# Layer 1 expert gating on the vector engine and the order of the vector engine's tile pipeline stages

A Trainium2 kernel in raw Bass, reviewed for correctness before it was run.

## The reference

~~~python
import numpy as np
import jax
import jax.numpy as jnp
def _softmax(x, axis=-1):
    return jax.nn.softmax(x, axis=axis)
def _gelu(x):
    return jax.nn.gelu(x, approximate=True)
def _silu(x):
    return jax.nn.silu(x)
def _sigmoid(x):
    return jax.nn.sigmoid(x)
def _layernorm(x, axis=-1, eps=1e-05):
    m = jnp.mean(x, axis=axis, keepdims=True)
    v = jnp.var(x, axis=axis, keepdims=True)
    return (x - m) / jnp.sqrt(v + eps)
def _scatter_add(tgt, idx, src, axis=0):
    return tgt.at[idx].add(src)
def _segment_sum(src, seg, n):
    return jax.ops.segment_sum(src, seg, n)
kernel_name = 'mk_recurrent_d2_jaxref_r8_f7e1cc'
def setup_inputs(seed: int=0):
    np.random.seed(seed)
    _w = jnp.asarray
    def _L0_attn_setup():
        import jax, jax.numpy as jnp
        import numpy as np
        D_MODEL = 256
        N_HEADS = 16
        HEAD_DIM = D_MODEL // N_HEADS
        BATCH = 2
        SEQ = 256
        def apply_rope(x):
            b, h, t, d = x.shape
            half = d // 2
            pos = jnp.arange(t, dtype=x.dtype)[:, None]
            inv_freq = 1.0 / 10000.0 ** (jnp.arange(half, dtype=x.dtype) / half)
            angles = pos * inv_freq[None, :]
            sin = jnp.sin(angles)[None, None]
            cos = jnp.cos(angles)[None, None]
            x1, x2 = (x[..., :half], x[..., half:])
            return jnp.concatenate([x1 * cos - x2 * sin, x1 * sin + x2 * cos], axis=-1)
        key = jax.random.key(seed)
        ks = jax.random.split(key, 5)
        scale = 1.0 / np.sqrt(D_MODEL)
        x = jax.random.normal(ks[0], (BATCH, SEQ, D_MODEL), dtype=jnp.float32)
        Wq = jax.random.normal(ks[1], (D_MODEL, D_MODEL), dtype=jnp.float32) * scale
        Wk = jax.random.normal(ks[2], (D_MODEL, D_MODEL), dtype=jnp.float32) * scale
        Wv = jax.random.normal(ks[3], (D_MODEL, D_MODEL), dtype=jnp.float32) * scale
        Wo = jax.random.normal(ks[4], (D_MODEL, D_MODEL), dtype=jnp.float32) * scale
        return {'x': x, 'Wq': Wq, 'Wk': Wk, 'Wv': Wv, 'Wo': Wo}
    _L0_attn_in = _L0_attn_setup()
    def _L0_ffn_setup():
        import jax, jax.numpy as jnp
        import numpy as np
        ALPHA = 1.702
        LIMIT = 7.0
        TOP_K = 4
        B, S, H = (1, 128, 256)
        E, D = (16, 256)
        key = jax.random.key(seed)
        ks = jax.random.split(key, 7)
        s = 0.02
        return {'hidden_states': jax.random.normal(ks[0], (B, S, H), dtype=jnp.float32), 'router_weight': jax.random.normal(ks[1], (E, H), dtype=jnp.float32) * s, 'router_bias': jax.random.normal(ks[2], (E,), dtype=jnp.float32) * s, 'gate_up_proj': jax.random.normal(ks[3], (E, H, 2 * D), dtype=jnp.float32) * s, 'gate_up_proj_bias': jax.random.normal(ks[4], (E, 2 * D), dtype=jnp.float32) * s, 'down_proj': jax.random.normal(ks[5], (E, D, H), dtype=jnp.float32) * s, 'down_proj_bias': jax.random.normal(ks[6], (E, H), dtype=jnp.float32) * s}
    _L0_ffn_in = _L0_ffn_setup()
    def _L1_attn_setup():
        import jax, jax.numpy as jnp
        import numpy as np
        B, N, E = (4, 512, 256)
        H_DIM = 256
        HEADS = 16
        DH = H_DIM // HEADS
        LN_EPS = 1e-05
        def _heads(t):
            b, n, _ = t.shape
            return t.reshape(b, n, HEADS, DH).transpose(0, 2, 1, 3)
        def _layernorm(x, g, b):
            mu = jnp.mean(x, axis=-1, keepdims=True)
            var = jnp.mean(jnp.square(x - mu), axis=-1, keepdims=True)
            return (x - mu) * jax.lax.rsqrt(var + LN_EPS) * g + b
        key = jax.random.key(seed)
        ks = jax.random.split(key, 10)
        s = 1.0 / np.sqrt(E)
        so = 1.0 / np.sqrt(H_DIM)
        return {'x': jax.random.normal(ks[0], (B, N, E), jnp.float32), 'Wqk': jax.random.normal(ks[1], (E, H_DIM), jnp.float32) * s, 'bqk': jnp.zeros((H_DIM,), jnp.float32), 'Wv': jax.random.normal(ks[2], (E, H_DIM), jnp.float32) * s, 'bv': jnp.zeros((H_DIM,), jnp.float32), 'Wu': jax.random.normal(ks[3], (E, H_DIM), jnp.float32) * s, 'bu': jnp.zeros((H_DIM,), jnp.float32), 'Wo': jax.random.normal(ks[4], (H_DIM, E), jnp.float32) * so, 'bo': jnp.zeros((E,), jnp.float32), 'ln_g': jnp.ones((H_DIM,), jnp.float32), 'ln_b': jnp.zeros((H_DIM,), jnp.float32)}
    _L1_attn_in = _L1_attn_setup()
    def _L1_ffn_setup():
        import jax, jax.numpy as jnp
        import numpy as np
        B, S, H = (1, 128, 256)
        E = 32
        K = 4
        I = 96
        SI = 512
        WSCALE = 0.02
        key = jax.random.key(seed)
        ks = jax.random.split(key, 8)
        inp = {'hidden_states': jax.random.normal(ks[0], (B, S, H), jnp.float32), 'router_w': jax.random.normal(ks[1], (H, E), jnp.float32) * WSCALE, 'w_gate': jax.random.normal(ks[2], (E, H, I), jnp.float32) * WSCALE, 'w_up': jax.random.normal(ks[3], (E, H, I), jnp.float32) * WSCALE, 'w_down': jax.random.normal(ks[4], (E, I, H), jnp.float32) * WSCALE, 'ws_gate': jax.random.normal(ks[5], (H, SI), jnp.float32) * WSCALE, 'ws_up': jax.random.normal(ks[6], (H, SI), jnp.float32) * WSCALE, 'ws_down': jax.random.normal(ks[7], (SI, H), jnp.float32) * WSCALE}
        return inp
    _L1_ffn_in = _L1_ffn_setup()
    _d = {'L0_attn_x': _L0_attn_in['x'], 'L0_attn_Wq': _L0_attn_in['Wq'], 'L0_attn_Wk': _L0_attn_in['Wk'], 'L0_attn_Wv': _L0_attn_in['Wv'], 'L0_attn_Wo': _L0_attn_in['Wo'], 'L0_ffn_router_weight': _L0_ffn_in['router_weight'], 'L0_ffn_router_bias': _L0_ffn_in['router_bias'], 'L0_ffn_gate_up_proj': _L0_ffn_in['gate_up_proj'], 'L0_ffn_gate_up_proj_bias': _L0_ffn_in['gate_up_proj_bias'], 'L0_ffn_down_proj': _L0_ffn_in['down_proj'], 'L0_ffn_down_proj_bias': _L0_ffn_in['down_proj_bias'], 'L1_attn_Wqk': _L1_attn_in['Wqk'], 'L1_attn_bqk': _L1_attn_in['bqk'], 'L1_attn_Wv': _L1_attn_in['Wv'], 'L1_attn_bv': _L1_attn_in['bv'], 'L1_attn_Wu': _L1_attn_in['Wu'], 'L1_attn_bu': _L1_attn_in['bu'], 'L1_attn_Wo': _L1_attn_in['Wo'], 'L1_attn_bo': _L1_attn_in['bo'], 'L1_attn_ln_g': _L1_attn_in['ln_g'], 'L1_attn_ln_b': _L1_attn_in['ln_b'], 'L1_ffn_router_w': _L1_ffn_in['router_w'], 'L1_ffn_w_gate': _L1_ffn_in['w_gate'], 'L1_ffn_w_up': _L1_ffn_in['w_up'], 'L1_ffn_w_down': _L1_ffn_in['w_down'], 'L1_ffn_ws_gate': _L1_ffn_in['ws_gate'], 'L1_ffn_ws_up': _L1_ffn_in['ws_up'], 'L1_ffn_ws_down': _L1_ffn_in['ws_down']}
    _x0 = _d['L0_attn_x']
    _d['L0_attn_x'] = jax.random.normal(jax.random.fold_in(jax.random.key(seed), 1), (4, 256, 256), dtype=_x0.dtype)
    del _x0
    return _d
def reference(L0_attn_x, L0_attn_Wq, L0_attn_Wk, L0_attn_Wv, L0_attn_Wo, L0_ffn_router_weight, L0_ffn_router_bias, L0_ffn_gate_up_proj, L0_ffn_gate_up_proj_bias, L0_ffn_down_proj, L0_ffn_down_proj_bias, L1_attn_Wqk, L1_attn_bqk, L1_attn_Wv, L1_attn_bv, L1_attn_Wu, L1_attn_bu, L1_attn_Wo, L1_attn_bo, L1_attn_ln_g, L1_attn_ln_b, L1_ffn_router_w, L1_ffn_w_gate, L1_ffn_w_up, L1_ffn_w_down, L1_ffn_ws_gate, L1_ffn_ws_up, L1_ffn_ws_down):
    def _L0_attn_ref(x, Wq, Wk, Wv, Wo):
        import jax, jax.numpy as jnp
        import numpy as np
        D_MODEL = 256
        N_HEADS = 16
        HEAD_DIM = D_MODEL // N_HEADS
        BATCH = 2
        SEQ = 256
        def apply_rope(x):
            b, h, t, d = x.shape
            half = d // 2
            pos = jnp.arange(t, dtype=x.dtype)[:, None]
            inv_freq = 1.0 / 10000.0 ** (jnp.arange(half, dtype=x.dtype) / half)
            angles = pos * inv_freq[None, :]
            sin = jnp.sin(angles)[None, None]
            cos = jnp.cos(angles)[None, None]
            x1, x2 = (x[..., :half], x[..., half:])
            return jnp.concatenate([x1 * cos - x2 * sin, x1 * sin + x2 * cos], axis=-1)
        b, t, _ = x.shape
        def proj(W):
            y = jnp.einsum('btd,ed->bte', x, W)
            return y.reshape(b, t, N_HEADS, HEAD_DIM).transpose(0, 2, 1, 3)
        q = apply_rope(proj(Wq))
        k = apply_rope(proj(Wk))
        v = proj(Wv)
        scores = jnp.einsum('bhqd,bhkd->bhqk', q, k) / np.sqrt(HEAD_DIM)
        causal = jnp.tril(jnp.ones((t, t), dtype=bool))
        scores = jnp.where(causal[None, None], scores, -jnp.inf)
        attn = jax.nn.softmax(scores, axis=-1)
        out = jnp.einsum('bhqk,bhkd->bhqd', attn, v)
        out = out.transpose(0, 2, 1, 3).reshape(b, t, D_MODEL)
        return jnp.einsum('btd,ed->bte', out, Wo)
    def _L0_ffn_ref(hidden_states, router_weight, router_bias, gate_up_proj, gate_up_proj_bias, down_proj, down_proj_bias):
        import jax, jax.numpy as jnp
        import numpy as np
        ALPHA = 1.702
        LIMIT = 7.0
        TOP_K = 4
        B, S, H = (1, 128, 256)
        E, D = (16, 256)
        batch, seq, hdim = hidden_states.shape
        x = hidden_states.reshape(-1, hdim)
        T = x.shape[0]
        logits = x @ router_weight.T + router_bias
        top_val, top_idx = jax.lax.top_k(logits, TOP_K)
        top_val = jax.nn.softmax(top_val, axis=-1)
        router_scores = jnp.zeros_like(logits).at[jnp.arange(T)[:, None], top_idx].set(top_val)
        gate_up = jnp.einsum('th,ehd->etd', x, gate_up_proj) + gate_up_proj_bias[:, None, :]
        gate = gate_up[..., ::2]
        up = gate_up[..., 1::2]
        gate = jnp.minimum(gate, LIMIT)
        up = jnp.clip(up, -LIMIT, LIMIT)
        glu = gate * jax.nn.sigmoid(gate * ALPHA)
        out = jnp.einsum('etd,edh->eth', (up + 1.0) * glu, down_proj) + down_proj_bias[:, None, :]
        out = out * router_scores.T[:, :, None]
        out = out.sum(axis=0)
        return out.reshape(batch, seq, hdim)
    def _L1_attn_ref(x, Wqk, bqk, Wv, bv, Wu, bu, Wo, bo, ln_g, ln_b):
        import jax, jax.numpy as jnp
        import numpy as np
        B, N, E = (4, 512, 256)
        H_DIM = 256
        HEADS = 16
        DH = H_DIM // HEADS
        LN_EPS = 1e-05
        def _heads(t):
            b, n, _ = t.shape
            return t.reshape(b, n, HEADS, DH).transpose(0, 2, 1, 3)
        def _layernorm(x, g, b):
            mu = jnp.mean(x, axis=-1, keepdims=True)
            var = jnp.mean(jnp.square(x - mu), axis=-1, keepdims=True)
            return (x - mu) * jax.lax.rsqrt(var + LN_EPS) * g + b
        q = x @ Wqk + bqk
        k = x @ Wqk + bqk
        v = jax.nn.silu(x @ Wv + bv)
        u = jax.nn.silu(x @ Wu + bu)
        q = jax.nn.elu(_heads(q))
        kh = jax.nn.elu(_heads(k))
        vh = _heads(v)
        kv = jnp.einsum('bhnd,bhne->bhde', kh, vh)
        out = jnp.einsum('bhnd,bhde->bhne', q, kv)
        out = out.transpose(0, 2, 1, 3).reshape(x.shape[0], x.shape[1], H_DIM)
        out = _layernorm(out, ln_g, ln_b)
        out = u * out
        return out @ Wo + bo
    def _L1_ffn_ref(hidden_states, router_w, w_gate, w_up, w_down, ws_gate, ws_up, ws_down):
        import jax, jax.numpy as jnp
        import numpy as np
        B, S, H = (1, 128, 256)
        E = 32
        K = 4
        I = 96
        SI = 512
        WSCALE = 0.02
        b, s, h = hidden_states.shape
        x = hidden_states.reshape(-1, h)
        T = x.shape[0]
        shared = jax.nn.silu(x @ ws_gate) * (x @ ws_up) @ ws_down
        logits = x @ router_w
        probs = jax.nn.softmax(logits.astype(jnp.float32), axis=-1)
        topw, topi = jax.lax.top_k(probs, K)
        topw = topw / jnp.sum(topw, axis=-1, keepdims=True)
        topw = topw.astype(hidden_states.dtype)
        combine = jnp.zeros((T, E), hidden_states.dtype).at[jnp.arange(T)[:, None], topi].add(topw)
        g = jnp.einsum('th,ehi->eti', x, w_gate)
        u = jnp.einsum('th,ehi->eti', x, w_up)
        hmid = jax.nn.silu(g) * u
        routed = jnp.einsum('eti,te,eih->th', hmid, combine, w_down)
        return (shared + routed).reshape(b, s, h)
    x = L0_attn_x
    xn = _layernorm(x, axis=-1)
    s = _L0_attn_ref(xn, L0_attn_Wq, L0_attn_Wk, L0_attn_Wv, L0_attn_Wo)
    g = _silu(_L0_ffn_ref(xn, L0_ffn_router_weight, L0_ffn_router_bias, L0_ffn_gate_up_proj, L0_ffn_gate_up_proj_bias, L0_ffn_down_proj, L0_ffn_down_proj_bias))
    x = x + s * g
    xn = _layernorm(x, axis=-1)
    s = _L1_attn_ref(xn, L1_attn_Wqk, L1_attn_bqk, L1_attn_Wv, L1_attn_bv, L1_attn_Wu, L1_attn_bu, L1_attn_Wo, L1_attn_bo, L1_attn_ln_g, L1_attn_ln_b)
    g = _silu(_L1_ffn_ref(xn, L1_ffn_router_w, L1_ffn_w_gate, L1_ffn_w_up, L1_ffn_w_down, L1_ffn_ws_gate, L1_ffn_ws_up, L1_ffn_ws_down))
    x = x + s * g
    return x
_drawn_inputs = setup_inputs
def setup_inputs(seed=0):
    import zlib
    import numpy as np
    out = dict(_drawn_inputs(seed))
    spreads = {'L1_attn_bqk': (0.0, 0.8),
     'L1_attn_bv': (0.0, 0.8),
     'L1_attn_bu': (0.0, 0.8),
     'L1_attn_bo': (0.0, 0.8),
     'L1_attn_ln_g': (1.0, 0.6),
     'L1_attn_ln_b': (0.0, 0.8)}
    factors = {'L0_attn_Wq': 8.0,
     'L0_attn_Wk': 8.0,
     'L0_attn_Wv': 8.0,
     'L0_attn_Wo': 8.0,
     'L0_ffn_router_weight': 8.0,
     'L0_ffn_router_bias': 8.0,
     'L0_ffn_gate_up_proj': 8.0,
     'L0_ffn_gate_up_proj_bias': 8.0,
     'L0_ffn_down_proj': 8.0,
     'L0_ffn_down_proj_bias': 8.0,
     'L1_attn_Wqk': 7.711,
     'L1_attn_Wv': 8.0,
     'L1_attn_Wu': 7.894,
     'L1_attn_Wo': 7.315,
     'L1_ffn_router_w': 8.0,
     'L1_ffn_w_gate': 8.0,
     'L1_ffn_w_up': 8.0,
     'L1_ffn_w_down': 8.0,
     'L1_ffn_ws_gate': 7.484,
     'L1_ffn_ws_up': 7.381,
     'L1_ffn_ws_down': 7.391}
    for name, (base, spread) in spreads.items():
        noise = np.random.default_rng([zlib.crc32(name.encode()), seed]).standard_normal(out[name].shape)
        drawn = base * np.exp(spread * noise) if base else spread * noise
        out[name] = jnp.asarray(drawn.astype(out[name].dtype))
    for name, factor in factors.items():
        out[name] = (out[name] * factor).astype(out[name].dtype)
    return out
~~~

## The kernel before

This version passed the check below.

Parts that the change does not touch are left out, as marked.

~~~python
import concourse.bass as bass
from concourse import mybir
from contextlib import ExitStack
P = 128
D = 256
KD = D // P
TOK = 1024
NTT = TOK // P
TOPK = 4
HEADS, DH = 16, 16
BATCH, SEQ = 4, 256
HALF = 8
MASKED = 1.0e30
E0, F0 = 16, 256
E1, F1 = 32, 96
SH = 512
LIMIT, ALPHA = 7.0, 1.702
EPS = 1e-5
def tiles_needed(experts):
    n = TOK * TOPK // P + experts - 1
    return -(-n // 4) * 4
NT0, NT1 = tiles_needed(E0), tiles_needed(E1)
C_ID, C_IOTA, C_TOK, C_MASK, C_TRI, C_BD, C_COS, C_SIN, C_PMOD, C_END = (
    0, 128, 256, 264, 392, 520, 648, 712, 776, 777)
def constants():
    import numpy as np
    c = np.zeros((P, C_END), np.float32)
    p, f = np.arange(P)[:, None], np.arange(P)[None, :]
    c[:, C_ID:C_ID + P] = p == f
    c[:, C_IOTA:C_IOTA + P] = f
    c[:, C_TOK:C_TOK + NTT] = p + P * np.arange(NTT)[None, :]
    c[:, C_MASK:C_MASK + P] = np.where(f > p, MASKED, 0.0)
    c[:, C_TRI:C_TRI + P] = p < f
# ... lines 34 to 36 left out
    for t in range(SEQ // P):
        ang = ((p + t * P).astype(np.float32) * freq[None, :]).astype(np.float32)
        co, si = np.cos(ang), np.sin(ang)
        for w, scale in ((0, -np.float32(DH) ** -0.5), (1, 1.0)):
# ... lines 41 to 45 left out
def build_program(nc, x, consts, wqkv0, wo0, wr0, rb0, gub0, dnb0, gu0, dn0,
                  wqvu1, b768, wo1, lnrow, bo1, wr1, gu1, dn1, wsgu, wsdn, out):
    f32, f32r, bf16, i32, u32 = mybir.dt.float32, mybir.dt.float32r, mybir.dt.bfloat16, mybir.dt.int32, mybir.dt.uint32
    ALU, ACT, AX = mybir.AluOpType, mybir.ActivationFunctionType, mybir.AxisListType
    ctx = ExitStack()
    with ctx:
        def sb(name, shape, dt=f32):
            return ctx.enter_context(nc.sbuf_tensor(name, shape, dt))
        def sem(name):
            return ctx.enter_context(nc.semaphore(name))
        xn_dram = [nc.dram_tensor(f"xn_rows{n}", (TOK, D), f32, kind="Internal").ap() for n in (0, 1)]
        ys_dram = [nc.dram_tensor(f"sorted_rows{n}", (nt * P, D), f32, kind="Internal").ap()
# ... lines 58 to 106 left out
        xgT = til[:, 1024:1536].rearrange("p (s k t) -> p s k t", s=2, k=KD)
        gbuf = til[:, 1536:2048].rearrange("p (s n) -> p s n", s=2)
        ubuf = til[:, 2048:2560].rearrange("p (s n) -> p s n", s=2)
        sig = til[:, 2560:3072].rearrange("p (s n) -> p s n", s=2)
        hbuf = til[:, 3072:3584].rearrange("p (s n) -> p s n", s=2)
        hT = til[:, 3584:4096].rearrange("p (s k t) -> p s k t", s=2, k=KD)
        ybuf = til[:, 4096:5120].rearrange("p (s n) -> p s n", s=4)
# ... lines 114 to 173 left out
        ps = ctx.enter_context(nc.psum_tensor("ps", [P, 8, 512], f32))
# ... lines 175 to 184 left out
        class Layer:
            def __init__(self, n):
                self.n, self.E, self.F, self.NT = n, (E0, E1)[n], (F0, F1)[n], (NT0, NT1)[n]
                self.KF, self.FP = -(-self.F // P), min(self.F, P)
                self.xnT = (xnT0, xnT1)[n]
# ... lines 190 to 213 left out
                self.sig_ready = sem(f"sigmoid_ready{n}")
                self.h1_ready = sem(f"half_gated{n}")
                self.h_ready = sem(f"hidden_ready{n}")
                self.hT_done = sem(f"hidden_turned{n}")
                self.hT_ready = sem(f"hT_ready{n}")
# ... lines 219 to 227 left out
        L = [Layer(0), Layer(1)]
# ... lines 229 to 241 left out
        def ge(eng, s, v):
            if not isinstance(v, int) or v > 0:
                eng.wait_ge(s, v)
        def run_steps(eng, total, body, first, rounds, stages):
            def step(u, g):
                for lag, every, work in stages:
                    v = u - lag
                    if v % every or (g is None and not 0 <= v < total):
                        continue
                    count = body // every
                    if g is None:
                        work(v // every, v // every % count)
                    else:
# ... lines 255 to 257 left out
            for u in range(min(lags), first):
                step(u, None)
            with eng.Fori(0, rounds) as g:
                for c in range(body):
                    step(first + c, g)
            for u in range(first + body * rounds, total + max(lags)):
                step(u, None)
        def run_tiles(eng, s, stages):
            run_steps(eng, s.NT, 4, 8, s.NT // 4 - 2, [(n, 1, stage) for n, stage in enumerate(stages) if stage])
        def run_heads(eng, stages):
            run_steps(eng, BATCH * HEADS, HEADS, 12, BATCH - 1, stages)
        block = ctx.enter_context(nc.Block())
        @block.sync
        def _(sp):
# ... lines 272 to 287 left out
            def store_tiles(s):
                rows = ys_dram[s.n].rearrange("(t p) d -> t p d", p=P)
                with sp.Fori(0, s.NT // 4) as g:
                    for j in range(4):
                        t = g * 4 + j
# ... lines 293 to 316 left out
        def _(po):
# ... lines 318 to 326 left out
            def gather_tiles(s):
                ge(po, s.xn_stored, 16 * NTT)
                po.wait_ge(s.idx_ready, 1)
                def one(t, j):
# ... lines 331 to 334 left out
                    here()
                    po.indirect_dma_start(xg[:, j, :], None, xn_dram[s.n],
                                          bass.IndirectOffsetOnAxis(ap=idxs[:, j:j + 1], axis=0))\
                      .then_inc(s.xg_full[j], 16)
# ... lines 339 to 343 left out
                if s.n == 0:
# ... lines 345 to 348 left out
                    with po.Fori(0, mixed) as g:
# ... lines 350 to 352 left out
                        rotate(g * 2 + 1, 1, g * 2 + 1)
                with po.Fori(0, s.NT // 4 - 1 - 2 * mixed) as g:
                    four(g + 1 + 2 * mixed)
            def rotate(i, tt, n):
# ... lines 357 to 359 left out
                def wide(a, lo, hi):
                    return a[:, :, lo:hi].unsqueeze(2).broadcast_to([P, 2, HEADS, hi - lo])
                po.tensor_tensor(rtmp[:, :, :, 0:half], raw[:, :, :, half:DH], wide(st, 0, half), ALU.mult).then_inc(s_rst, 1)
                po.tensor_tensor(rtmp[:, :, :, half:DH], raw[:, :, :, 0:half], wide(st, half, DH), ALU.mult).then_inc(s_rst, 1)
                po.wait_ge(s_rst, n * 3 + 2)
                here()
                po.tensor_tensor(raw, raw, wide(ct, 0, DH), ALU.mult).then_inc(s_rst, 1)
                po.wait_ge(s_rst, n * 3 + 3)
                here()
# ... lines 369 to 371 left out
            def gather_back(s, i, j):
# ... lines 373 to 377 left out
                for k in range(TOPK):
                    po.indirect_dma_start(cg[:, j, k, :], None, ys_dram[s.n],
                                          bass.IndirectOffsetOnAxis(ap=idx4[:, j, k:k + 1], axis=0))\
                      .then_inc(s.cg_full[j], 16)
            def tiles_stored(s):
                for j in range(4):
                    po.wait_ge(s.y_stored[j], 16 * (s.NT // 4))
            link(po.memset(gub_bf[:, :], 0.0))
            link(po.memset(dnb_bf[:, :], 0.0))
# ... lines 387 to 401 left out
            def split(b, j):
# ... lines 403 to 414 left out
                for tt in range(2):
                    for w in range(2):
                        po.tensor_tensor(places(tt, w, 0).bitcast(f32r), twice(raw[tt][:, w, :, :]), one([P, HALF, 2, DH]), ALU.mult)\
                          .then_inc(s_hi, 1)
                po.wait_ge(s_hi, b * 8 + 4 * j + 4)
# ... lines 420 to 425 left out
            def values(b, j):
# ... lines 427 to 429 left out
                po.tensor_tensor(vst[:, j, :, :, 0:DH], v_rows[:, bass.ds(b * 2, 2), HALF * DH * j:HALF * DH * (j + 1)]
                                 .rearrange("p t (h d) -> p t h d", d=DH), one([P, 2, HALF, DH]), ALU.mult).then_inc(s_vst, 1)
            def fetch(b, j):
                po.tensor_copy(idx4[:, j, :], slotu[0][:, bass.ds(b * 2 * TOPK + j * TOPK, TOPK)]).then_inc(L[0].icol4, 1)
                po.wait_ge(L[0].icol4, b * 2 + j + 1)
                here()
                for k in range(TOPK):
                    po.indirect_dma_start(cg[:, j, k, :], None, ys_dram[0],
                                          bass.IndirectOffsetOnAxis(ap=idx4[:, j, k:k + 1], axis=0))                      .then_inc(L[0].cg_full[j], 16)
            def total(b, j):
# ... lines 440 to 474 left out
        def _(ac):
# ... lines 476 to 491 left out
            def tiles(s):
                ac.wait_ge(s.idx_ready, 1)
                def turn(t, j):
# ... lines 495 to 497 left out
                    ac.activation(xgT[:, j % 2, :, :], ps[:, j % 2, 0:D].rearrange("p (k t) -> p k t", k=KD), ACT.Copy)\
                      .then_inc(s.xgT_ready, 1)
                def gate(t, j):
                    if s.n == 0:
                        ac.wait_ge(s.g_ready, t + 1)
                        ac.activation(sig[:, j % 2, 0:s.F], gbuf[:, j % 2, :], ACT.Sigmoid, scale=ALPHA)\
                          .then_inc(s.sig_ready, 1)
                    else:
                        ac.wait_ge(s.gu_done, t + 1)
                        if not isinstance(t, int) or t >= 2:
                            ac.wait_ge(s.h_ready, t - 1)
                        ac.activation(sig[:, j % 2, 0:s.F], ps[:, 2 + j % 2, 0:s.F], ACT.Sigmoid)\
                          .then_inc(s.sig_ready, 1)
                def weigh(t, j):
# ... lines 512 to 514 left out
                    ac.activation(ybuf[:, j, :], ps[:, 6 + j % 2, 0:D], ACT.Copy, scale=wtile[:, bass.ds(t, 1)])\
                      .then_inc(s.y_ready, 1)
                run_tiles(ac, s, (turn, gate, None, weigh))
            norm_and_turn(L[0])
            def qkv0(i):
# ... lines 520 to 597 left out
        def _(pe):
# ... lines 599 to 644 left out
            def place(s, i):
                pe.wait_ge(s.ab_ready, i + 1)
                for k in range(TOPK):
                    mm = pe.matmul(ps[:, 2, 0:2 * s.NT], amat[:, i % 2, k, :], bmat[:, i % 2, k, 0:2 * s.NT],
                                   start=(i == 0 and k == 0), stop=(i == NTT - 1 and k == TOPK - 1))
                mm.then_inc(s.ab_used, 1)
            def tiles(s):
# ... lines 652 to 672 left out
                def up(t, j):
                    e = pe.snap((before if j == 3 else now)[j], min_val=0, max_val=s.E - 1)
                    if not isinstance(t, int) or t >= 2:
                        pe.wait_ge(s.h_ready, t - 1)
                    b0, w = 2 + j % 2, 2 * s.F
                    if s.n == 0:
# ... lines 679 to 685 left out
                def turn_h(t, j):
                    pe.wait_ge(s.h_ready, t + 1)
                    if not isinstance(t, int) or t >= 2:
                        pe.wait_ge(s.hT_ready, t - 1)
                    for k in range(s.KF):
                        mm = pe.transpose(ps[0:s.FP, 4 + j % 2, k * P:(k + 1) * P], hbuf[:, j % 2, k * s.FP:(k + 1) * s.FP], ident)
                    mm.then_inc(s.hT_done, 1)
                def down(t, j):
# ... lines 694 to 704 left out
                    mm.then_inc(s.y_done, 1)
                run_steps(pe, s.NT, 4, 8, s.NT // 4 - 2, [(0, 1, turn), (0, 4, experts), (1, 1, up), (2, 1, turn_h), (3, 1, down)])
            turn_and_route(L[0])
            project(L[0], 0)
# ... lines 709 to 816 left out
            pe.wait_ge(s_row1, 2)
            for b in range(BATCH):
                for g in range(2):
                    for tt in range(2):
                        i = 2 * b + tt
                        mm = pe.transpose(ps[:, b % 2, g * SEQ + tt * P:g * SEQ + (tt + 1) * P], q1r[:, i, g * P:(g + 1) * P], ident) \
                            if b < 2 or not (g == 0 and tt == 0) else None
                        if mm is None:
                            pe.wait_ge(s_qT1r, b - 1)
                            mm = pe.transpose(ps[:, b % 2, 0:P], q1r[:, i, 0:P], ident)
                mm.then_inc(s_qT1, 1)
                if b >= 2:
                    pe.wait_ge(s_kvr, b - 1)
                for g in range(2):
                    for tt in range(2):
                        i = 2 * b + tt
                        mm = pe.matmul(ps[:, 6 + b % 2, g * P:(g + 1) * P], q1r[:, i, g * P:(g + 1) * P], v1r[:, i, g * P:(g + 1) * P],
                                       start=(tt == 0), stop=(tt == 1))
                mm.then_inc(s_kv, 1)
                pe.wait_ge(s_kvr, b + 1)
                pe.wait_ge(s_qT1r, b + 1)
                for tt in range(2):
                    i = 2 * b + tt
                    if i >= 2:
                        pe.wait_ge(s_a1, i - 1)
                        pe.wait_ge(s_bn1, i - 1)
                    for g in range(2):
                        mm = pe.matmul(ps[:, 2 + i % 2, g * P:(g + 1) * P], q1T[:, g, i * P:(i + 1) * P], kvb[:, b % 2, g, :],
                                       start=True, stop=True)
                    mm.then_inc(s_o1, 1)
            pe.wait_ge(s_shrow, NTT)
            for i in range(NTT + 1):
                if i < NTT:
                    pe.wait_ge(s_a1n, i + 1)
                    if i >= 2:
                        pe.wait_ge(s_a1Tr, i - 1)
                    for k in range(KD):
                        mm = pe.transpose(ps[:, 4 + i % 2, k * P:(k + 1) * P], a1r[:, i, k * P:(k + 1) * P], ident)
                    mm.then_inc(s_a1T, 1)
                if i >= 1:
                    pe.wait_ge(s_a1Tr, i)
                    if i >= 3:
                        pe.wait_ge(s_s1, i - 2)
                    for k in range(KD):
                        mm = pe.matmul(ps[:, 6 + (i - 1) % 2, 0:D], a1T[:, (i - 1) % 2, k, :], wo1_sb[:, k, :],
                                       start=(k == 0), stop=(k == KD - 1))
                    mm.then_inc(s_wo1, 1)
        @block.vector
        def _(ve):
            chain = [0]
            def link(ins):
                chain[0] += 1
                ins.then_inc(s_dve, 1)
                ve.wait_ge(s_dve, chain[0])
            def normalise(s):
                for i in range(NTT):
                    if s.n == 0 or i == 0:
                        pass
                    ins = ve.bn_stats(bnst[:, i, :], xr[:, i, :])
                link(ins)
                for i in range(NTT):
                    ins = ve.bn_aggr(mv[:, i, :], bnst[:, i, :])
                link(ins)
                ve.tensor_scalar(sd[:, :], mv[:, :, 1], EPS, None, ALU.add).then_inc(s.ve_ready, 1)
                ve.wait_ge(s.sd_ready, 1)
                link(ve.reciprocal(rstd[:, :], sd[:, :]))
                for i in range(NTT):
                    ve.tensor_scalar(xn[:, i, :], xr[:, i, :], mv[:, i, 0:1], rstd[:, i:i + 1], ALU.subtract, ALU.mult)\
                      .then_inc(s.xn_ready, 1)
            def route(s):
                E, NT = s.E, s.NT
                lg = lgt[:, 0:NTT * E].rearrange("p (t e) -> p t e", e=E)
                ohv = oh[:, 0:NTT * TOPK * E].rearrange("p (t k e) -> p t k e", t=NTT, e=E) if NTT * TOPK * E <= 1024 else None
                s4 = sl4[:, 0:NTT * TOPK * E].rearrange("p (t k e) -> p t k e", t=NTT, e=E)
                ve.wait_ge(s.logits_done, 1)
                out_l = ps[:, 2, 0:NTT * E].rearrange("p (t e) -> p t e", e=E)
                if s.n == 0:
                    link(ve.tensor_tensor(lg, out_l, rb0_sb[:, :].unsqueeze(1).broadcast_to([P, NTT, E]), ALU.add))
                else:
                    link(ve.tensor_copy(lg, out_l))
                for i in range(NTT):
                    ins = ve.max(top[:, i, :], lg[:, i, :])
                link(ins)
                ve.tensor_tensor(wraw[:, :, :], top[:, :, 0:TOPK], top[:, :, 0:1].broadcast_to([P, NTT, TOPK]), ALU.subtract)\
                  .then_inc(s.wexp_in, 1)
                for i in range(NTT):
                    ins = ve.max_index(topi[:, i, :], top[:, i, :], lg[:, i, :])
                link(ins)
                link(ve.tensor_copy(topf[:, :, :], topi[:, :, 0:TOPK]))
                oh2 = oh[:, 0:NTT * TOPK * E].rearrange("p (n e) -> p n e", e=E)
                link(ve.tensor_tensor(oh2, iota[:, 0:E].unsqueeze(1).broadcast_to([P, NTT * TOPK, E]),
                                      topf[:, :, :].rearrange("p t k -> p (t k)").unsqueeze(2).broadcast_to([P, NTT * TOPK, E]),
                                      ALU.is_equal))
                with nc.allow_low_precision("zeros and ones: a token's four experts differ"):
                    ve.tensor_reduce(mcnt[:, 0:NTT * E].rearrange("p (t e) -> p t e", e=E), ohv.rearrange("p t k e -> p t e k"),
                                     AX.X, ALU.add).then_inc(s.m_ready, 1)
                ve.wait_ge(s.wexp_out, 1)
                link(ve.tensor_reduce(wsum[:, :], wraw[:, :, :], AX.X, ALU.add))
                link(ve.reciprocal(wsum[:, :], wsum[:, :]))
                link(ve.tensor_tensor(wtop[:, :, :], wraw[:, :, :], wsum[:, :].unsqueeze(2).broadcast_to([P, NTT, TOPK]), ALU.mult))
                ve.wait_ge(s.rank_done, 1)
                link(ve.tensor_scalar(nti[:, 0:E], ps[:, 3, 256:256 + E], float(P - 1), None, ALU.add))
                link(ve.tensor_scalar(nti[:, 0:E], nti[:, 0:E], 7, 7, ALU.arith_shift_right, ALU.logical_shift_left))
                link(ve.tensor_copy(nts[:, 0:E], nti[:, 0:E]))
                link(ve.tensor_tensor_scan(enda[:, 0:E], ones_e[:, 0:E], nts[:, 0:E], 0.0, ALU.mult, ALU.add))
                link(ve.tensor_tensor(base[:, 0:E], enda[:, 0:E], nts[:, 0:E], ALU.subtract))
                link(ve.tensor_tensor(lg, ps[:, 3, 0:NTT * E].rearrange("p (t e) -> p t e", e=E),
                                      base[:, 0:E].unsqueeze(1).broadcast_to([P, NTT, E]), ALU.add))
                link(ve.tensor_tensor(s4, ohv, lg.unsqueeze(2).broadcast_to([P, NTT, TOPK, E]), ALU.mult))
                link(ve.tensor_reduce(slotf[:, :], s4.rearrange("p t k e -> p (t k) e"), AX.X, ALU.add))
                ve.tensor_copy(slotu[s.n][:, :], slotf[:, :])
                link(ve.tensor_copy(sloti[:, :], slotf[:, :]))
                ve.tensor_scalar(tq[:, :], sloti[:, :], 7, None, ALU.arith_shift_right)
                link(ve.tensor_scalar(sloti[:, :], sloti[:, :], P - 1, None, ALU.bitwise_and))
                ve.tensor_copy(tqf[:, :], tq[:, :])
                link(ve.tensor_copy(smf[:, :], sloti[:, :]))
                for i in range(NTT):
                    if i >= 2:
                        ve.wait_ge(s.ab_used, i - 1)
                    pick = slice(i * TOPK, (i + 1) * TOPK)
                    ve.tensor_tensor(amat[:, i % 2, :, :], iota.unsqueeze(1).broadcast_to([P, TOPK, P]),
                                     smf[:, pick].unsqueeze(2).broadcast_to([P, TOPK, P]), ALU.is_equal)
                    bm = bmat[:, i % 2, :, :]
                    link(ve.tensor_tensor(bm[:, :, 0:NT], iota[:, 0:NT].unsqueeze(1).broadcast_to([P, TOPK, NT]),
                                          tqf[:, pick].unsqueeze(2).broadcast_to([P, TOPK, NT]), ALU.is_equal))
                    link(ve.tensor_tensor(bm[:, :, NT:2 * NT], bm[:, :, 0:NT], wtop[:, i, :].unsqueeze(2).broadcast_to([P, TOPK, NT]), ALU.mult))
                    ve.tensor_scalar(bm[:, :, 0:NT], bm[:, :, 0:NT], tokid[:, i:i + 1], None, ALU.mult).then_inc(s.ab_ready, 1)
                half = NT // 2
                for q in range(2):
                    sl = sl4[:, 0:half * E].rearrange("p (t e) -> p t e", e=E)
                    link(ve.scalar_tensor_tensor(out=sl, in0=iota[:, q * half:(q + 1) * half].unsqueeze(2).broadcast_to([P, half, E]),
                                                 scalar=float(P), in1=enda[:, 0:E].unsqueeze(1).broadcast_to([P, half, E]),
                                                 op0=ALU.mult, op1=ALU.is_ge))
                    link(ve.tensor_reduce(texf[:, q * half:(q + 1) * half], sl, AX.X, ALU.add))
                link(ve.tensor_scalar(texf[:, 0:NT], texf[:, 0:NT], float(E - 1), None, ALU.min))
                link(ve.tensor_copy(texi[:, 0:NT], texf[:, 0:NT]))
                if s.n == 0:
                    link(ve.tensor_scalar(selc[:, :], texf[0:96, 0:NT], pmod[0:96, :], None, ALU.is_equal))
                ve.wait_ge(s.ab_used, NTT)
                link(ve.tensor_copy(gidx[:, 0:NT], ps[:, 2, 0:NT]))
                ve.tensor_copy(wtile[:, 0:NT], ps[:, 2, NT:2 * NT]).then_inc(s.idx_ready, 1)
            def tiles(s):
                F = s.F
                def gate(t, j):
                    ve.wait_ge(s.gu_done, t + 1)
                    g, u = ps[:, 2 + j % 2, 0:F], ps[:, 2 + j % 2, F:2 * F]
                    if s.n == 0:
                        ve.tensor_scalar(gbuf[:, j % 2, :], g, LIMIT, None, ALU.min).then_inc(s.g_ready, 1)
                        ve.tensor_scalar(ubuf[:, j % 2, :], u, LIMIT, -LIMIT, ALU.min, ALU.max).then_inc(s.u_ready, 1)
                        ve.wait_ge(s.u_ready, t + 1)
                        ve.scalar_tensor_tensor(out=ubuf[:, j % 2, :], in0=ubuf[:, j % 2, :], scalar=1.0, in1=gbuf[:, j % 2, :],
                                                op0=ALU.add, op1=ALU.mult).then_inc(s.h1_ready, 1)
                        ve.wait_ge(s.h1_ready, t + 1)
                        ve.wait_ge(s.sig_ready, t + 1)
                    else:
                        ve.wait_ge(s.sig_ready, t + 1)
                        ve.tensor_tensor(gbuf[:, j % 2, 0:F], sig[:, j % 2, 0:F], g, ALU.mult).then_inc(s.h1_ready, 1)
                        ve.wait_ge(s.h1_ready, t + 1)
                    if not isinstance(t, int) or t >= 2:
                        ve.wait_ge(s.hT_done, t - 1)
                    if s.n == 0:
                        ve.tensor_tensor(hbuf[:, j % 2, :], ubuf[:, j % 2, :], sig[:, j % 2, :], ALU.mult).then_inc(s.h_ready, 1)
                    else:
                        ve.tensor_tensor(hbuf[:, j % 2, 0:F], gbuf[:, j % 2, 0:F], u, ALU.mult).then_inc(s.h_ready, 1)
                def turned(t, j):
                    ve.wait_ge(s.hT_done, t + 1)
                    if not isinstance(t, int) or t >= 2:
                        ve.wait_ge(s.y_done, t - 1)
                    ve.tensor_copy(hT[0:s.FP, j % 2, 0:s.KF, :],
                                   ps[0:s.FP, 4 + j % 2, 0:s.KF * P].rearrange("p (k t) -> p k t", t=P)).then_inc(s.hT_ready, 1)
                run_tiles(ve, s, (None, gate, turned, None))
            ve.memset(ones_bf[:, :], 1.0).then_inc(s_cbf, 1)
            link(ve.memset(ones_e[:, :], 1.0))
            ve.wait_ge(s_cst, 16)
            for dst, c in ((ident_bf, C_ID), (mask_bf, C_MASK), (tri_bf, C_TRI)):
                ve.tensor_copy(dst[:, :], cst[:, c:c + P]).then_inc(s_cbf, 1)
            ve.wait_ge(s_x, 16)
            ve.wait_ge(s_wr, 32)
            normalise(L[0])
            route(L[0])
            tiles(L[0])
            def smallest(h, j):
                ve.wait_ge(s_sc, h + 1)
                for tt, cols in ((0, slice(0, P)), (1, slice(P, 3 * P))):
                    ve.tensor_reduce(mxs[:, j % 4, tt:tt + 1], ps[:, 1 + j % 2, cols], AX.X, ALU.min).then_inc(s_mx, 1)
            def probs_turned(h, j):
                ve.wait_ge(s_pT, h + 1)
                ve.tensor_copy(prT[:, j % 2, :], ps[:, 3 + j % 2, 0:3 * P]).then_inc(s_pTr, 1)
            def attended(n, j):
                ve.wait_ge(s_pv, n + 2)
                ve.tensor_copy(otb, ps[:, 5 + j, :]).then_inc(s_otr, 1)
            def scale_rows(n, j):
                ve.wait_ge(s_oa, n + 1)
                o = ps[:, 7, :].rearrange("p (t h d) -> p t h d", t=2, d=32)
                ve.reciprocal(rec[:, :, :], o[:, :, :, DH]).then_inc(s_rec, 1)
                ve.wait_ge(s_rec, n + 1)
                ve.tensor_tensor(ost.rearrange("p t (h d) -> p t h d", d=DH), o[:, :, :, 0:DH],
                                 rec[:, :, :].unsqueeze(3).broadcast_to([P, 2, HALF, DH]), ALU.mult).then_inc(s_on, 1)
            def gate0(b, j):
                ve.wait_ge(s_fe, b + 1)
                ve.scalar_tensor_tensor(out=fsil, in0=ftanh, scalar=1.0, in1=fsum, op0=ALU.add, op1=ALU.mult).then_inc(s_sil, 1)
            def residual(b, j):
                ve.wait_ge(s_sil, b + 1)
                ve.wait_ge(s_wo, b + 1)
                ve.scalar_tensor_tensor(out=fsil, in0=fsil, scalar=0.5, in1=ps[:, 7, :].rearrange("p (t n) -> p t n", t=2),
                                        op0=ALU.mult, op1=ALU.mult).then_inc(s_s, 1)
                ve.wait_ge(s_s, b + 1)
                rows = xr[:, bass.ds(b * 2, 2), :]
                ve.tensor_tensor(rows, rows, fsil, ALU.add).then_inc(s_x1, 1)
            run_heads(ve, [(-2, 1, smallest), (0, 1, probs_turned), (HALF, HALF, attended), (10, HALF, scale_rows),
                           (19, HEADS, gate0), (22, HEADS, residual)])
            ve.wait_ge(s_x1, BATCH)
            normalise(L[1])
            route(L[1])
            tiles(L[1])
            def table(lo):
                return b768_sb[:, lo:lo + D].unsqueeze(1).broadcast_to([P, NTT, D])
            ve.wait_ge(L[1].qkv_read, NTT)
            ve.wait_ge(s_small1, 48)
            ve.tensor_tensor(v1r, v1r, table(D), ALU.add).then_inc(s_z, 1)
            ve.tensor_tensor(u1r, u1r, table(2 * D), ALU.add).then_inc(s_z, 1)
            ve.tensor_tensor(q1r, q1r, table(0), ALU.add).then_inc(s_z, 1)
            ve.wait_ge(s_z, 3)
            ve.wait_ge(s_e, 1)
            ve.tensor_tensor(v1r, v1r, rowtmp[:, 0, :, :], ALU.mult).then_inc(s_row1, 1)
            ve.wait_ge(s_e, 2)
            link(ve.tensor_tensor(u1r, u1r, rowtmp[:, 1, :, :], ALU.mult))
            def shared(h, m):
                n = 4 * h + m
                ve.wait_ge(s_shsig, n + 1)
                if h == 1 and m == 0:
                    ve.wait_ge(s_sdn, 4)
                link(ve.tensor_tensor(shs[:, n % 2, :], shs[:, n % 2, :], ps[:, n % 2, :], ALU.mult))
                ve.tensor_tensor(shg[:, m, :], shs[:, n % 2, :], ps[:, 2 + n % 2, :], ALU.mult).then_inc(s_shr, 1)
            for h in range(2):
                for m in range(4):
                    shared(h, m)
            ve.wait_ge(s_e, 3)
            link(ve.tensor_scalar(rowtmp[:, 0, :, :], rowtmp[:, 0, :, :], 1.0, -1.0, ALU.min, ALU.add))
            ve.scalar_tensor_tensor(out=q1r, in0=q1r, scalar=0.0, in1=rowtmp[:, 0, :, :], op0=ALU.max, op1=ALU.add)\
              .then_inc(s_row1, 1)
            def stats(i):
                ve.wait_ge(s_o1, i + 1)
                ve.wait_ge(s_a1, i + 1)
                ve.bn_stats(bnst[:, i, :], ps[:, 2 + i % 2, 0:D]).then_inc(s_bn1, 1)
            for j in (2, 3):
                ve.wait_ge(L[1].y_stored[j], 4 * NT1)
            for b in range(BATCH):
                ve.wait_ge(s_kv, b + 1)
                if b >= 2:
                    ve.wait_ge(s_o1, 2 * b - 2)
                ve.tensor_tensor(kvb[:, b % 2, :, :], ps[:, 6 + b % 2, 0:D].rearrange("p (g n) -> p g n", g=2),
                                 bdiag.unsqueeze(1).broadcast_to([P, 2, P]), ALU.mult).then_inc(s_kvr, 1)
                stats(2 * b)
                stats(2 * b + 1)
            ve.wait_ge(s_bn1, NTT)
            for i in range(NTT):
                ins = ve.bn_aggr(mv[:, i, :], bnst[:, i, :])
            link(ins)
            ve.tensor_scalar(sd[:, :], mv[:, :, 1], EPS, None, ALU.add).then_inc(s_ln1, 1)
            ve.wait_ge(s_sd1, 1)
            link(ve.reciprocal(rstd[:, :], sd[:, :]))
            for i in range(NTT):
                link(ve.tensor_scalar(a1r[:, i, :], a1r[:, i, :], mv[:, i, 0:1], rstd[:, i:i + 1], ALU.subtract, ALU.mult))
                link(ve.tensor_tensor(a1r[:, i, :], a1r[:, i, :], lng_sb, ALU.mult))
                link(ve.tensor_tensor(a1r[:, i, :], a1r[:, i, :], lnb_sb[:, :], ALU.add))
                ve.tensor_tensor(a1r[:, i, :], a1r[:, i, :], u1r[:, i, :], ALU.mult).then_inc(s_a1n, 1)
                if i >= 2:
                    ve.wait_ge(s_wo1, i - 1)
                    ve.tensor_tensor(s1r[:, i - 2, :], ps[:, 6 + i % 2, 0:D], bo1_sb, ALU.add).then_inc(s_s1, 1)
            for i in (NTT - 2, NTT - 1):
                ve.wait_ge(s_wo1, i + 1)
                ve.tensor_tensor(s1r[:, i, :], ps[:, 6 + i % 2, 0:D], bo1_sb, ALU.add).then_inc(s_s1, 1)
            ve.wait_ge(s_s1, NTT)
            ve.wait_ge(s_shrow, NTT)
            for i in range(NTT):
                j = i % 2
                ve.wait_ge(L[1].cg_full[j], 64 * (i // 2 + 1))
                ve.tensor_tensor(csum.rearrange("p (k n) -> p k n", k=2), cg[:, j, 0:2, :], cg[:, j, 2:4, :], ALU.add)\
                  .then_inc(L[1].cg_read, 1)
                ve.wait_ge(L[1].cg_read, i + 1)
                link(ve.tensor_tensor(fbuf[:, j, :], csum[:, 0:D], csum[:, D:2 * D], ALU.add))
                link(ve.tensor_tensor(fbuf[:, j, :], fbuf[:, j, :], sh1r[:, i, :], ALU.add, ))
                ve.engine_nop().then_inc(L[1].f_ready, 1)
                link(ve.tensor_tensor(s1r[:, i, :], s1r[:, i, :], fbuf[:, j, :], ALU.mult))
                ve.wait_ge(L[1].fsig_ready, i + 1)
                link(ve.tensor_tensor(s1r[:, i, :], s1r[:, i, :], fsig[:, j, :], ALU.mult))
                ve.tensor_tensor(xr[:, i, :], xr[:, i, :], s1r[:, i, :], ALU.add).then_inc(L[1].g_done, 1)
def kernel(**inputs):
    import numpy as np
    import concourse.bacc as bacc
    from concourse.bass_utils import run_bass_kernel_spmd
    a = {k: np.asarray(v) for k, v in inputs.items()}
    def rows(w):
        return np.ascontiguousarray(w.reshape(-1, P, w.shape[-1]).transpose(1, 0, 2))
    def experts(w):
        e, h, n = w.shape
        p = min(h, P)
        return np.ascontiguousarray(w.reshape(e, h // p, p, n).transpose(2, 0, 1, 3).reshape(p, e, -1))
    def apart(w):
        return np.concatenate([w[..., ::2], w[..., 1::2]], axis=-1)
    arrays = dict(
        x=a["L0_attn_x"].reshape(TOK, D),
        consts=constants(),
        wqkv0=rows(np.concatenate([a["L0_attn_Wq"].T, a["L0_attn_Wk"].T, a["L0_attn_Wv"].T], axis=1)),
        wo0=rows(a["L0_attn_Wo"].T),
        wr0=rows(a["L0_ffn_router_weight"].T),
        rb0=a["L0_ffn_router_bias"].reshape(1, E0),
        gub0=apart(a["L0_ffn_gate_up_proj_bias"]),
        dnb0=a["L0_ffn_down_proj_bias"],
        gu0=experts(apart(a["L0_ffn_gate_up_proj"])),
        dn0=experts(a["L0_ffn_down_proj"]),
        wqvu1=rows(np.concatenate([a["L1_attn_Wqk"], a["L1_attn_Wv"], a["L1_attn_Wu"]], axis=1)),
        b768=np.concatenate([a["L1_attn_bqk"], a["L1_attn_bv"], a["L1_attn_bu"]]).reshape(1, 3 * D),
        wo1=rows(a["L1_attn_Wo"]),
        lnrow=np.stack([a["L1_attn_ln_g"], a["L1_attn_ln_b"]]),
        bo1=a["L1_attn_bo"].reshape(1, D),
        wr1=rows(a["L1_ffn_router_w"]),
        gu1=experts(np.concatenate([a["L1_ffn_w_gate"], a["L1_ffn_w_up"]], axis=-1)),
        dn1=experts(a["L1_ffn_w_down"]),
        wsgu=rows(np.concatenate([a["L1_ffn_ws_gate"], a["L1_ffn_ws_up"]], axis=1)),
        wsdn=rows(a["L1_ffn_ws_down"]),
    )
    arrays = {k: np.ascontiguousarray(v) for k, v in arrays.items()}
    nc = bacc.Bacc("TRN2", target_bir_lowering=False, num_devices=1)
    args = [nc.dram_tensor("in_" + k, v.shape, mybir.dt.from_np(v.dtype), kind="ExternalInput").ap() for k, v in arrays.items()]
    args.append(nc.dram_tensor("out", (TOK, D), mybir.dt.float32, kind="ExternalOutput").ap())
# ... lines 1144 to 1147 left out
~~~

## The change

The change shortens the vector engine's part of the expert tile pipeline. In layer 1 the product with the gate projection now runs as soon as the gate/up matmul is done, and the sigmoid is multiplied in last, so the first multiply overlaps the scalar engine's sigmoid. The stage that evacuates the turned hidden tile moves one step later and runs ahead of the gate, so that ready work is issued before the gate's waits.

~~~diff
--- before.py
+++ after.py
@@ -968,24 +968,24 @@
                                                 op0=ALU.add, op1=ALU.mult).then_inc(s.h1_ready, 1)
                         ve.wait_ge(s.h1_ready, t + 1)
                         ve.wait_ge(s.sig_ready, t + 1)
                     else:
+                        ve.tensor_tensor(gbuf[:, j % 2, 0:F], ubuf[:, j % 2, 0:F], g, ALU.mult).then_inc(s.h1_ready, 1)
+                        ve.wait_ge(s.h1_ready, t + 1)
                         ve.wait_ge(s.sig_ready, t + 1)
-                        ve.tensor_tensor(gbuf[:, j % 2, 0:F], sig[:, j % 2, 0:F], g, ALU.mult).then_inc(s.h1_ready, 1)
-                        ve.wait_ge(s.h1_ready, t + 1)
                     if not isinstance(t, int) or t >= 2:
                         ve.wait_ge(s.hT_done, t - 1)
                     if s.n == 0:
                         ve.tensor_tensor(hbuf[:, j % 2, :], ubuf[:, j % 2, :], sig[:, j % 2, :], ALU.mult).then_inc(s.h_ready, 1)
                     else:
-                        ve.tensor_tensor(hbuf[:, j % 2, 0:F], gbuf[:, j % 2, 0:F], u, ALU.mult).then_inc(s.h_ready, 1)
+                        ve.tensor_tensor(hbuf[:, j % 2, 0:F], gbuf[:, j % 2, 0:F], sig[:, j % 2, 0:F], ALU.mult).then_inc(s.h_ready, 1)
                 def turned(t, j):
                     ve.wait_ge(s.hT_done, t + 1)
                     if not isinstance(t, int) or t >= 2:
                         ve.wait_ge(s.y_done, t - 1)
                     ve.tensor_copy(hT[0:s.FP, j % 2, 0:s.KF, :],
                                    ps[0:s.FP, 4 + j % 2, 0:s.KF * P].rearrange("p (k t) -> p k t", t=P)).then_inc(s.hT_ready, 1)
-                run_tiles(ve, s, (None, gate, turned, None))
+                run_steps(ve, s.NT, 4, 8, s.NT // 4 - 2, [(3, 1, turned), (1, 1, gate)])
             ve.memset(ones_bf[:, :], 1.0).then_inc(s_cbf, 1)
             link(ve.memset(ones_e[:, :], 1.0))
             ve.wait_ge(s_cst, 16)
             for dst, c in ((ident_bf, C_ID), (mask_bf, C_MASK), (tri_bf, C_TRI)):
~~~

## The check

The check is the build for the chip, then a run in the instruction-level simulator with its race detector on. The run must end, and the outputs must be finite and agree with the reference within bounds. The ways it can end:

A. it passes
B. a data race: two accesses to the same memory (SBUF, PSUM or DRAM) that nothing orders, a PSUM bank conflict among them
C. a semaphore race: a wait that different increments can meet, or an increment or clear that is not ordered with a wait and can change what the wait sees
D. deadlock or hang: instructions wait on each other for ever, whether the build finds the cycle, the simulator stops, or the run times out
E. NaN or inf turns up in an output or on the way
F. wrong values: finite, but they differ from the reference by more than the check allows
G. a read of memory that was never written or still holds another tile's data, or an access out of bounds
H. the build refuses the kernel: no space, an operand or instruction that the hardware rules do not allow, or a check of the builder such as low-precision accumulation
I. the chip stops the program with an error

## The review, before the run

**Stage schedule.** `tiles_needed` gives NT0 = 48 and NT1 = 64. The new call is `[(3, 1, turned), (1, 1, gate)]` with first = 8 and `NT // 4 - 2` rounds.
- For NT1, u runs 1..7, then 8..63 in 14 rounds of 4, then 64..66. `gate` covers t = 0..63 and `turned` covers t = 0..63, once each.
- Slots stay `t % 4`, and PE already uses lag 3 through the same helper.

**Deadlock.** At step u the vector engine runs `turned(u-3)` and then `gate(u-1)`.
- `turned(u-3)` needs `turn_h(u-3)` (PE step u-1) and `down(u-5)` (PE step u-2).
- `gate(u-1)` needs `up(u-1)`, which PE issues in step u before `down(u-3)`. It also needs `turn_h(u-3)`.
- PE's `up(u-1)` needs `gate(u-3)`. `turn_h(u-2)` needs `gate(u-2)` and `turned(u-4)`. `down(u-3)` needs `turned(u-3)`, which is first in the vector step.
- There is no cycle.

**Buffer reuse.**
- hT is rewritten after `ve.wait_ge(s.y_done, t - 1)`.
- Banks 4/5 are rewritten after `hT_ready >= t - 1`, and hbuf after `hT_done >= t - 1`.
- In layer 1, sig is rewritten after ACT waits `h_ready >= t - 1`. The last multiply, which raises h_ready, is now the reader of sig, so this holds.
- PE overwrites banks 2/3 after h_ready. That follows both the vector read (h1_ready waited) and the ACT read (sig_ready waited).
- `h1_ready`, `sig_ready`, `h_ready` and `hT_ready` still get one increment per tile, and every wait threshold is t+1 or t-1 as before. No semaphore race is visible.

**Banks 2/3, layer 1: ACT against the vector engine.** ACT runs `ac.wait_ge(s.gu_done, t + 1)` and then the Sigmoid of `ps[:, 2 + j % 2, 0:s.F]`.
- Before the change, the vector engine waited `sig_ready >= t + 1` ahead of its first read of that bank, so the two readers were ordered.
- Now `tensor_tensor(gbuf, ubuf, g)` follows only `gu_done >= t + 1`, and the `sig_ready` wait comes after it. Nothing orders the vector read against the ACT read. Both cover all 128 partitions of one bank and even the same 96 columns.
- ACT's extra wait, `h_ready >= t - 1`, was already met when PE ran `up(t)`, so both engines are released by the same increment.
- With the skill's rough PSUM costs, ACT takes (172+96)/1.2 ≈ 223 ns and the vector engine (120+96)/0.96 ≈ 225 ns. Overlap is expected on many of the 64 tiles.
- The Trainium skill's page "PSUM — Partial Sum Buffer" says two engines on one bank and quadrant collide even when both only read.
- The kernel respects this elsewhere: `stats` waits `s_a1` for each tile before `bn_stats` reads the bank that ACT copies.

**ubuf, layer 1.** The new first operand is `ubuf[:, j % 2, 0:F]`. Its only visible writers are the two instructions in the `s.n == 0` branch.
- ACT's layer 1 `gate` writes only sig. GpSimd and DMA cannot reach PSUM, so no unseen stage of theirs can bring u over.
- `u = ps[:, 2 + j % 2, F:2 * F]` is computed and then unused in layer 1.
- The result is g · sigmoid(g) · (whatever layer 0 or an alias of `til` left there) instead of silu(g) · u. Every routed expert row of layer 1 is then wrong, and so is the output.
- Layer 0 wrote all 256 columns of both slots, so the bytes are initialised and probably finite. That argues against G and E.
- Aliases of this region in the omitted lines could add a further race.

**Operand rules.** Each multiply has at most one PSUM input. Shapes are [128, 96] throughout, and the SBUF operands start at partition 0. The builder has nothing to refuse.

**Least trust.** The layer 1 first multiply carries two faults: an unordered read of the bank ACT is reading, and an operand nobody fills. The race detector speaks during the run, before outputs are compared, so the bank conflict should come first. If it ignores two reads, the wrong values remain.

A 2%, B 59%, C 1%, D 2%, E 2%, F 30%, G 3%, H 1%, I 0%.

Forecast: B

## The result

The version failed with a data race.

~~~text
PsumBankConflict: PSUM bank conflict (core 0): Activation READ(ps) and the earlier DVE READ(ps) both use PSUM bank 2, partitions 0-31, and nothing orders them: the earlier instruction is DVE instruction #683 and engine Activation is only synchronized with DVE instructions through #682. Two engines may not access one 2048-byte PSUM bank within the same 32-partition quadrant at the same time, reads included and whether or not their bytes overlap (here partitions 0-127 on DVE and 0-127 on Activation): the bank is one single-ported RAM per partition and the hardware does not arbitrate. On trn2 the NEFF runs to completion and NRT reports TRAINIUM_NC_ERROR_TYPE_PSUM_COLLISION (NRT_EXEC_COMPLETED_WITH_ERR, code 1004), a colliding read can return corrupted data and a colliding Activation or DVE write is mostly dropped; measured for every pairing of a PE write, an Activation read or write and a DVE read or write in one block, clean across quadrants and across banks. Order the two with a semaphore wait, or put them on different banks. (neuron-cc's scheduler fences such pairs, in a pass concourse does not run; Tile serializes the accesses to each PSUM bank.)
Prior Instruction I-4833 : DVE TensorTensor wait:S[gate_up_done1]>=1 out=[dt.float32@til_set+1536:[[5120, 128], [1, 96]]] in=[dt.float32@til_set+2048:[[5120, 128], [1, 96]], dt.float32@ps_set+1024:[[4096, 128], [1, 96]]] op=AluOpType.mult  update:S[half_gated1]++1
Current Instruction I-1582 : ACT Activation wait:S[gate_up_done1]>=1 out=[dt.float32@til_set+2560:[[5120, 128], [1, 96]]] in=[dt.float32@ps_set+1024:[[4096, 128], [1, 96]], 0, 1, 0] func=ActivationFunctionType.Sigmoid  update:S[sigmoid_ready1]++1
~~~

## The repair

A later version passed the same check. Against the failing version:

~~~diff
--- before.py
+++ after.py
@@ -963,27 +963,27 @@
                     if s.n == 0:
                         ve.tensor_scalar(gbuf[:, j % 2, :], g, LIMIT, None, ALU.min).then_inc(s.g_ready, 1)
                         ve.tensor_scalar(ubuf[:, j % 2, :], u, LIMIT, -LIMIT, ALU.min, ALU.max).then_inc(s.u_ready, 1)
                         ve.wait_ge(s.u_ready, t + 1)
                         ve.scalar_tensor_tensor(out=ubuf[:, j % 2, :], in0=ubuf[:, j % 2, :], scalar=1.0, in1=gbuf[:, j % 2, :],
                                                 op0=ALU.add, op1=ALU.mult).then_inc(s.h1_ready, 1)
                         ve.wait_ge(s.h1_ready, t + 1)
                         ve.wait_ge(s.sig_ready, t + 1)
                     else:
-                        ve.tensor_tensor(gbuf[:, j % 2, 0:F], ubuf[:, j % 2, 0:F], g, ALU.mult).then_inc(s.h1_ready, 1)
+                        ve.wait_ge(s.sig_ready, t + 1)
+                        ve.tensor_tensor(gbuf[:, j % 2, 0:F], sig[:, j % 2, 0:F], g, ALU.mult).then_inc(s.h1_ready, 1)
                         ve.wait_ge(s.h1_ready, t + 1)
-                        ve.wait_ge(s.sig_ready, t + 1)
                     if not isinstance(t, int) or t >= 2:
                         ve.wait_ge(s.hT_done, t - 1)
                     if s.n == 0:
                         ve.tensor_tensor(hbuf[:, j % 2, :], ubuf[:, j % 2, :], sig[:, j % 2, :], ALU.mult).then_inc(s.h_ready, 1)
                     else:
-                        ve.tensor_tensor(hbuf[:, j % 2, 0:F], gbuf[:, j % 2, 0:F], sig[:, j % 2, 0:F], ALU.mult).then_inc(s.h_ready, 1)
+                        ve.tensor_tensor(hbuf[:, j % 2, 0:F], gbuf[:, j % 2, 0:F], u, ALU.mult).then_inc(s.h_ready, 1)
                 def turned(t, j):
                     ve.wait_ge(s.hT_done, t + 1)
                     if not isinstance(t, int) or t >= 2:
                         ve.wait_ge(s.y_done, t - 1)
                     ve.tensor_copy(hT[0:s.FP, j % 2, 0:s.KF, :],
                                    ps[0:s.FP, 4 + j % 2, 0:s.KF * P].rearrange("p (k t) -> p k t", t=P)).then_inc(s.hT_ready, 1)
                 run_steps(ve, s.NT, 4, 8, s.NT // 4 - 2, [(3, 1, turned), (1, 1, gate)])
             ve.memset(ones_bf[:, :], 1.0).then_inc(s_cbf, 1)
             link(ve.memset(ones_e[:, :], 1.0))
~~~

## Which parts matter

Each of these was run through the same check:

- only the part of the repair at lines 972 to 974 (from `ve.tensor_tensor(gbuf[:, j % 2, 0:F], ubuf[:, j % 2, 0:F], g, ALU.mult`) of the failing version: gave wrong values ("output 0 (4, 256, 256): relative error 3.114e-01 (under 2e-2 is asked for); farthest at (2, 226, 47): 5663.87109375 for 11936.41796875")
- only the part of the repair at lines 980 to 980 (from `ve.tensor_tensor(hbuf[:, j % 2, 0:F], gbuf[:, j % 2, 0:F], sig[:, j % `) of the failing version: failed with a data race, as before

## Why

The fault lies in the layer 1 branch of the vector engine's `gate`. The failing version issues `ve.tensor_tensor(gbuf[:, j % 2, 0:F], ubuf[:, j % 2, 0:F], g, ALU.mult)` before `ve.wait_ge(s.sig_ready, t + 1)`. Here `g` is `ps[:, 2 + j % 2, 0:F]`, in PSUM bank 2 or 3.

The scalar engine's layer 1 `gate` reads the same columns of the same bank with `ac.activation(sig[:, j % 2, 0:s.F], ps[:, 2 + j % 2, 0:s.F], ACT.Sigmoid)`. Its waits are `ac.wait_ge(s.gu_done, t + 1)` and, from t = 2 on, `ac.wait_ge(s.h_ready, t - 1)`. The second only covers the vector engine's work on tile t - 2 and earlier.

After the change, both engines' reads for tile t therefore hang on `gu_done` reaching t + 1, and neither waits for the other. The message shows this for the first tile: both instructions carry `wait:S[gate_up_done1]>=1`, so t = 0. Both read `ps_set+1024`, which is column 0 of bank 2 (2 × 512), 96 columns over 128 partitions. The vector instruction is #683, and Activation is synchronized with DVE only through #682.

In the version before, the vector engine waited on `sig_ready` before its first read of the bank. That wait served two needs: it made `sig` available as an operand, and it put the scalar engine's bank read before the vector engine's. Once the first multiply no longer used `sig`, the wait moved down and the second need was left unmet.

The repair's first hunk puts `ve.wait_ge(s.sig_ready, t + 1)` ahead of the first multiply and gives that multiply `sig` again. The wait is the line that orders the reads. Reuse of the bank is covered as well: PE's `up` for tile t + 2 waits `h_ready >= t + 1`, which the last vector multiply of tile t raises. This is a real order, not a silenced check.

The runs of parts agree. With the first hunk alone the data race no longer appears and the run ends in wrong values, relative error 3.114e-01. That is expected by arithmetic: the first multiply gives g · sig and the untouched last multiply gives g · sig · sig, with `u` never used. With the last multiply alone restored, the early read stays and the race remains as before. So the second hunk does not affect the race, but the values need it.

A second fault in the failing version is read from the code. In layer 1, as far as the printed lines show, the up projection does not enter the product. `u` is unused, and no line printed writes layer 1 data to `ubuf`. The intended order would need u in the product somewhere.

No run isolates this. The failing run stopped at the race, and the wrong values of the first part run come from g · sig · sig, with a second sigmoid in the place of `u`, not from `ubuf`. Moving only the wait up and keeping the `ubuf` operand is not run. By the code it would remove the race and still compute wrong values.

The new stage order, `run_steps(ve, s.NT, 4, 8, s.NT // 4 - 2, [(3, 1, turned), (1, 1, gate)])`, stays in the version that passed and has nothing to do with the failure.

## On a chip

Yes, it would do harm if the two reads overlap: the tool's message and the Trainium skill's page "PSUM — Partial Sum Buffer" both say that two engines on one bank and quadrant collide, reads included, with a run that ends in code 1004 and reads that can return wrong data. Apart from that, the multiply by `ubuf` would give wrong layer 1 rows on a chip too; that rests on the code alone and was not run.

## The review in hindsight

The review chose B and named the cause. The deciding step was to list what each engine waits for before its read of bank `2 + j % 2`: "Nothing orders the vector read against the ACT read." It also checked that the scalar engine's `h_ready >= t - 1` wait adds no order for the current tile. The message shows the same pair of instructions and the same shared wait on `gate_up_done1`.

It rightly cleared the new stage order, which the passing version keeps. Its second finding, that `ubuf` gets no layer 1 data and `u` goes unused, is sound reading that no run isolates. The estimate of about 223 and 225 ns was not needed for the forecast: the message complains that nothing orders the pair, not of measured overlap.

## What to carry to other kernels

When a wait moves because an operand is no longer needed there, check what else it ordered; here the wait for the sigmoid also kept two engines off one PSUM bank. For each PSUM read, list the other engines that touch that bank and quadrant, readers included, and find the wait that separates them. Two engines released by the same semaphore value are not ordered with each other by that value. When the factors of a product are rearranged, check that each factor still enters exactly once: the part run that kept the sigmoid twice gave wrong values after the race was gone.
